# A change to a kernel

A Trainium2 kernel in Tile for eight cores. Each change is traced through the code before it is run; then its result is given, and at the end why.

## The reference

~~~python
import numpy as np
import jax
import jax.numpy as jnp
def _softmax(x, axis=-1):
    return jax.nn.softmax(x, axis=axis)
def _gelu(x):
    return jax.nn.gelu(x, approximate=True)
def _silu(x):
    return jax.nn.silu(x)
def _sigmoid(x):
    return jax.nn.sigmoid(x)
def _layernorm(x, axis=-1, eps=1e-05):
    m = jnp.mean(x, axis=axis, keepdims=True)
    v = jnp.var(x, axis=axis, keepdims=True)
    return (x - m) / jnp.sqrt(v + eps)
def _scatter_add(tgt, idx, src, axis=0):
    return tgt.at[idx].add(src)
def _segment_sum(src, seg, n):
    return jax.ops.segment_sum(src, seg, n)
kernel_name = 'mk_adj_preln_d2_adj_r2_f7a256'
def setup_float32(seed: int=0):
    np.random.seed(seed)
    _w = jnp.asarray
    def _rec_inputs():
        import jax
        import jax.numpy as jnp
        _gk = jax.random.key(0)
        x = 7.22e-05 + 1 * jax.random.normal(jax.random.fold_in(_gk, 1), (4096, 512), jnp.float32)
        _a = jax.random.bernoulli(jax.random.fold_in(_gk, 2), 0.00195312, (4096, 4096))
        _a = jnp.logical_or(_a, jnp.swapaxes(_a, -1, -2))
        _a = jnp.logical_or(_a, jnp.eye(4096, dtype=bool))
        _af = _a.astype(jnp.float32)
        adj = _af
        return (x, adj)
    x, adj = _rec_inputs()
    def _L0_gnn_setup():
        import jax, jax.numpy as jnp
        import numpy as np
        N = 4096
        D = 512
        key = jax.random.key(0)
        ks = jax.random.split(key, 13)
        w_scale = 1.0 / np.sqrt(D)
        inp = {'query': jax.random.normal(ks[0], (N, D), dtype=jnp.float32), 'key': jax.random.normal(ks[1], (N, D), dtype=jnp.float32), 'value': jax.random.normal(ks[2], (N, D), dtype=jnp.float32), 'adj_matrix': jax.random.randint(ks[3], (N, N), 0, 2).astype(jnp.float32), 'Wq': jax.random.normal(ks[4], (D, D), dtype=jnp.float32) * w_scale, 'bq': jax.random.normal(ks[5], (D,), dtype=jnp.float32) * 0.01, 'Wk': jax.random.normal(ks[6], (D, D), dtype=jnp.float32) * w_scale, 'bk': jax.random.normal(ks[7], (D,), dtype=jnp.float32) * 0.01, 'Wv': jax.random.normal(ks[8], (D, D), dtype=jnp.float32) * w_scale, 'bv': jax.random.normal(ks[9], (D,), dtype=jnp.float32) * 0.01, 'Wm': jax.random.normal(ks[10], (D, D), dtype=jnp.float32) * w_scale, 'bm': jax.random.normal(ks[11], (D,), dtype=jnp.float32) * 0.01}
        return inp
    _L0_gnn_all = _L0_gnn_setup()
    _L0_gnn_in = {k: v for k, v in _L0_gnn_all.items() if k in ('key', 'value', 'Wq', 'bq', 'Wk', 'bk', 'Wv', 'bv', 'Wm', 'bm')}
    del _L0_gnn_all
    def _L1_gnn_setup():
        import jax, jax.numpy as jnp
        import numpy as np
        N = 4096
        IN_FEATURES = 512
        OUT_FEATURES = 512
        key = jax.random.key(0)
        k_x, k_adj, k_w, k_b = jax.random.split(key, 4)
        x = jax.random.normal(k_x, (N, IN_FEATURES), dtype=jnp.float32)
        adj = jax.random.uniform(k_adj, (N, N), dtype=jnp.float32)
        stdv = 1.0 / np.sqrt(OUT_FEATURES)
        weight = jax.random.uniform(k_w, (IN_FEATURES, OUT_FEATURES), dtype=jnp.float32, minval=-stdv, maxval=stdv)
        bias = jax.random.uniform(k_b, (OUT_FEATURES,), dtype=jnp.float32, minval=-stdv, maxval=stdv)
        return {'x': x, 'adj': adj, 'weight': weight, 'bias': bias}
    _L1_gnn_all = _L1_gnn_setup()
    _L1_gnn_in = {k: v for k, v in _L1_gnn_all.items() if k in ('weight', 'bias')}
    del _L1_gnn_all
    return {'x': x, 'adj': adj, 'L0_gnn_key': _L0_gnn_in['key'], 'L0_gnn_value': _L0_gnn_in['value'], 'L0_gnn_Wq': _L0_gnn_in['Wq'], 'L0_gnn_bq': _L0_gnn_in['bq'], 'L0_gnn_Wk': _L0_gnn_in['Wk'], 'L0_gnn_bk': _L0_gnn_in['bk'], 'L0_gnn_Wv': _L0_gnn_in['Wv'], 'L0_gnn_bv': _L0_gnn_in['bv'], 'L0_gnn_Wm': _L0_gnn_in['Wm'], 'L0_gnn_bm': _L0_gnn_in['bm'], 'L1_gnn_weight': _L1_gnn_in['weight'], 'L1_gnn_bias': _L1_gnn_in['bias']}
def reference_float32(x, adj, L0_gnn_key, L0_gnn_value, L0_gnn_Wq, L0_gnn_bq, L0_gnn_Wk, L0_gnn_bk, L0_gnn_Wv, L0_gnn_bv, L0_gnn_Wm, L0_gnn_bm, L1_gnn_weight, L1_gnn_bias):
    import jax
    import jax.numpy as jnp
    def _L0_gnn_ref(query, key, value, adj_matrix, Wq, bq, Wk, bk, Wv, bv, Wm, bm):
        import jax, jax.numpy as jnp
        import numpy as np
        N = 4096
        D = 512
        q = query @ Wq.T + bq
        k = key @ Wk.T + bk
        v = value @ Wv.T + bv
        scale = q.shape[0] ** 0.5
        scores = jnp.einsum('nd,md->nm', q, k) / scale
        adj_scores = scores * adj_matrix
        adj_scores = jnp.where(jnp.abs(adj_scores) < 1e-05, -1000000000.0, adj_scores)
        prob = jax.nn.softmax(adj_scores, axis=-1)
        x = jnp.einsum('nm,md->nd', prob, v)
        return x @ Wm.T + bm
    def _L1_gnn_ref(x, adj, weight, bias):
        import jax, jax.numpy as jnp
        import numpy as np
        N = 4096
        IN_FEATURES = 512
        OUT_FEATURES = 512
        support = jnp.matmul(x, weight)
        output = jnp.matmul(adj, support)
        return output + bias
    h = jnp.maximum(_layernorm(x, axis=-1), 0.0)
    x = x + _L0_gnn_ref(h, L0_gnn_key, L0_gnn_value, adj, L0_gnn_Wq, L0_gnn_bq, L0_gnn_Wk, L0_gnn_bk, L0_gnn_Wv, L0_gnn_bv, L0_gnn_Wm, L0_gnn_bm)
    h = jnp.maximum(_layernorm(x, axis=-1), 0.0)
    x = x + _L1_gnn_ref(h, adj, L1_gnn_weight, L1_gnn_bias)
    return x
_drawn_inputs = setup_float32
def setup_float32(seed=0):
    import zlib
    import numpy as np
    out = dict(_drawn_inputs(seed))
    spreads = {}
    factors = {'L0_gnn_bq': 64.0,
     'L0_gnn_bk': 64.0,
     'L0_gnn_bv': 5.008,
     'L0_gnn_bm': 4.352,
     'L1_gnn_bias': 8.0}
    for name, (base, spread) in spreads.items():
        noise = np.random.default_rng([zlib.crc32(name.encode()), seed]).standard_normal(out[name].shape)
        drawn = base * np.exp(spread * noise) if base else spread * noise
        out[name] = jnp.asarray(drawn.astype(out[name].dtype))
    for name, factor in factors.items():
        out[name] = (out[name] * factor).astype(out[name].dtype)
    return out
def setup_inputs():
    return {k: jnp.asarray(v).astype(jnp.bfloat16) for k, v in setup_float32(0).items()}
def reference(**inputs):
    out = reference_float32(**{k: v.astype(jnp.float32) for k, v in inputs.items()})
    return jax.tree.map(lambda v: v.astype(jnp.bfloat16), out)
~~~

## The kernel

This version passes the check below.

~~~python
from contextlib import ExitStack
import concourse.bass as bass
import concourse.tile as tile
from concourse import mybir
from concourse.masks import make_identity
from concourse.replica_groups import PhysicalAddress, get_dma_mask_from_physical, logical_to_physical_core_id
BF = mybir.dt.bfloat16
F32 = mybir.dt.float32
U32 = mybir.dt.uint32
U16 = mybir.dt.uint16
ALU = mybir.AluOpType
ACT = mybir.ActivationFunctionType
E = mybir.EngineType
GROUPS = [list(range(8))]
DOWN = 1e-9
S0 = DOWN / 64.0
THR = 1e-5 * DOWN
def input_shard_spec():
    cores = ("core_a", "core_b", "hbm")
    return {"L0_gnn_Wm": (cores, None), "L0_gnn_bm": (cores,)}
def kernel(tc, ins, outs):
    nc = tc.nc
    x_d, adj_d = ins["x"], ins["adj"]
    out_d = outs[0]
    pid = nc.partition_id()
    def rows(ap):
        return ap.rearrange("(p i t) d -> t p i d", p=128, i=8)
    with (
        tc.tile_pool(name="const", bufs=1) as const,
        tc.tile_pool(name="big", bufs=1) as big,
        tc.psum_pool(name="psA", bufs=4) as psA,
        tc.psum_pool(name="psV", bufs=2) as psV,
        tc.psum_pool(name="psT", bufs=2) as psT,
        ExitStack() as ctx,
    ):
        ctx.enter_context(tc.manual_schedule(engines={E.PE, E.SP, E.Activation, E.DVE, E.Pool}))
        keyT = [big.tile([128, 8, 512], BF, name=f"keyT{q}", offset=q * 8192) for q in range(4)]
        val = [big.tile([128, 8, 2, 512], BF, name=f"val{h}", offset=32768 + h * 16384) for h in range(2)]
        warm = const.tile([128, 512], BF, name="lb")
        nc.vector.memset(warm[:], 0.0)
        ident = const.tile([128, 128], BF, name="ident")
        make_identity(nc, ident[:])
        mhalf = const.tile([128, 4], F32, name="mhalf")
        nc.gpsimd.memset(mhalf[:], -0.5)
        qkT = const.tile([128, 4, 512], BF, name="qkT")
        xb = const.tile([128, 4, 512], BF, name="xb")
        wl = const.tile([128, 4, 512], BF, name="wl")
        W2g = const.tile([128, 8, 320], BF, name="W2g")
        bvB = const.tile([128, 4, 128], BF, name="bvB")
        bm_l = const.tile([128, 64], BF, name="bm_l")
        c_s = const.tile([128, 4], F32, name="c_s")
        bqk_s = const.tile([128, 4], F32, name="bqk_s")
        def mm(ps, lhsT, rhs, start, stop):
            nc.tensor.matmul(ps, lhsT, rhs, start=start, stop=stop)
        evac_n = [0]
        def evac(out, in_):
            evac_n[0] += 1
            if evac_n[0] % 2:
                nc.scalar.copy(out, in_)
            else:
                nc.vector.tensor_copy(out, in_)
        def transposes(src):
            ps = psT.tile([128, 512], BF, name="tp")
            for a in range(4):
                nc.tensor.transpose(ps[:, a * 128 : a * 128 + 128], src[:, a * 128 : a * 128 + 128], ident[:])
            return ps
        work = ctx.enter_context(tc.tile_pool(name="work", bufs=2))
        av = rows(adj_d)
        def load_adj(t):
            a = work.tile([128, 4096], BF, name="adj", bufs=4)
            nc.sync.dma_start(a[:].unsqueeze(1), av[t, :, bass.ds(pid, 1), :])
            return a
        def load_val(h, r=slice(0, 8)):
            nc.sync.dma_start(
                val[h][:, r], ins["L0_gnn_value"].rearrange("(p h r u) d -> h p r u d", p=128, h=2, u=2)[h, :, r]
            )
        wm = const.tile([64, 512], BF, name="wm")
        wmT = const.tile([128, 4, 64], BF, name="wmT")
        w2l = const.tile([128, 320], BF, name="w2l")
        wv = wl
        vecs = const.tile([128, 3, 4], BF, name="vecs")
        lb = warm
        def load_adjq(t):
            a = work.tile([128, 4, 1024], BF, name="adj", bufs=4)
            for q in range(4):
                nc.sync.dma_start(
                    a[q * 32 : q * 32 + 32, :, :].unsqueeze(2),
                    av[t, :, bass.ds(pid, 1), q * 1024 : q * 1024 + 1024].rearrange("(b j) i m -> j b i m", b=4),
                )
            return a
        def transpose_adj(a, dst):
            d = dst[:].rearrange("p r b f -> p r (b f)").bitcast(U32).rearrange("p r (b n) -> p r b n", b=4)
            for bn in range(4):
                nc.vector.transpose(d[:, :, bn, :], a[:, bn, :].bitcast(U32).rearrange("p (j r) -> p r j", r=16))
        chains = []
        open_cc = []
        def tick():
            for c in list(chains):
                c[0] -= 1
                if c[0] == 0:
                    try:
                        c[0] = next(c[1])
                    except StopIteration:
                        chains.remove(c)
        mx, w, ds, nmx, rden = {}, {}, {}, {}, {}
        open_q = []
        exps = []
        trs = []
        def finish_quarter(mid=None):
            if not open_q:
                if mid:
                    mid()
                return
            t, q, w_, mk = open_q.pop()
            nc.vector.tensor_scalar(mk[:], mk[:], THR, None, ALU.is_lt)
            if mid:
                mid()
            nc.vector.tensor_tensor_reduce(
                w_[:], w_[:], mk[:], 1.0 / DOWN, -3.0e38, ALU.subtract, ALU.max, mx[t][:, q : q + 1]
            )
            if q == 3:
                nmx[t] = work.tile([128, 1], F32, name="nmx", bufs=4)
                nc.vector.tensor_reduce(nmx[t][:], mx[t][:], mybir.AxisListType.X, ALU.max, negate=True)
                ds[t] = work.tile([128, 4], F32, name="ds", bufs=4)
                exps.extend((t, k) for k in range(4))
        def exponentials(n):
            for t, q in exps[:n]:
                nc.scalar.activation(w[t][q][:], w[t][q][:], ACT.Exp, bias=nmx[t][:], accum_out=ds[t][:, q : q + 1])
            trs.extend(exps[:n])
            del exps[:n]
        def shuffles(n):
            for t, q in trs[:n]:
                tp = work.tile([128, 512], U32, name="tpq", bufs=4)
                nc.vector.transpose(
                    tp[:].rearrange("p (n r) -> p r n", r=16), w[t][q][:].bitcast(U32).rearrange("p (j r) -> p r j", r=16)
                )
                for bn in range(4):
                    (nc.sync, nc.gpsimd)[bn % 2].dma_start(
                        PTs[t % 2][q * 32 : q * 32 + 32, bn, :].bitcast(U32), tp[bn * 32 : bn * 32 + 32, :]
                    )
                if q == 3:
                    den = work.tile([128, 1], F32, name="den")
                    nc.vector.tensor_reduce(den[:], ds[t][:], mybir.AxisListType.X, ALU.add)
                    rden[t] = work.tile([128, 1], F32, name="rden", bufs=4)
                    nc.vector.reciprocal(rden[t][:], den[:])
            del trs[:n]
        def dve_magnitude(t, q):
            return t > 0 and q % 2 or (t, q) == (0, 0)
        def scores(t, q):
            a = adjs[t]
            if q == 0:
                mx[t] = work.tile([128, 4], F32, name="mx", bufs=4)
                w[t] = []
            t1 = work.tile([128, 1024], BF, name="t1", bufs=3)
            for c in range(2):
                ps = psA.tile([128, 512], F32, name="sc")
                for kb in range(4):
                    mm(
                        ps[:],
                        qkT[:, kb, t * 128 : t * 128 + 128],
                        keyT[q][:, 4 * c : 4 * c + 4, kb * 128 : kb * 128 + 128],
                        kb == 0,
                        kb == 3,
                    )
                nc.scalar.activation(t1[:, c * 512 : c * 512 + 512], ps[:], ACT.Identity, bias=c_s[:, t : t + 1])
            if open_q and not dve_magnitude(*open_q[0][:2]):
                nc.scalar.activation(open_q[0][3][:], open_q[0][2][:], ACT.Abs)
            shuffles(2)
            exponentials(2)
            w_ = work.tile([128, 1024], BF, name="w", bufs=6)
            n = 512 if (t, q) == (0, 0) else 1024
            for i in range(0, 1024, n):
                nc.vector.tensor_tensor(w_[:, i : i + n], t1[:, i : i + n], a[:, q * 1024 + i : q * 1024 + i + n], ALU.mult)
            mk = work.tile([128, 1024], BF, name="mk")
            def magnitude():
                if dve_magnitude(t, q):
                    nc.vector.tensor_scalar(mk[:].bitcast(U16), w_[:].bitcast(U16), 0x7FFF, None, ALU.bitwise_and)
            finish_quarter(magnitude)
            open_q.append((t, q, w_, mk))
            w[t].append(w_)
            if (t, q) == (0, 0):
                finish_quarter()
        with tc.tile_pool(name="head", bufs=1) as hp:
            cc = ctx.enter_context(ExitStack())
            ccA = cc.enter_context(
                tc.collective(replica_groups=GROUPS, shared_outs=[k[:] for k in keyT] + [W2g[:]], sems=5)
            )
            def bcast(sem, dst, src):
                inc = ccA.remote_dma_broadcast_einops(dst, src, remote_sem=ccA.sems[sem], repeat="R p f -> S p R f")
                ccA.wait_inc(ccA.sems[sem], inc, acquire=[dst])
            wq = hp.tile([128, 4, 512], BF, name="wq")
            wk = hp.tile([128, 4, 512], BF, name="wk")
            nc.scalar.dma_start(wq[:], ins["L0_gnn_Wq"].rearrange("(p k) d -> p k d", p=128))
            nc.sync.dma_start(
                xb[:].unsqueeze(1), x_d.rearrange("(p i t) d -> p i t d", p=128, i=8)[:, bass.ds(pid, 1), :, :]
            )
            nc.sync.dma_start(wk[:], ins["L0_gnn_Wk"].rearrange("(p k) d -> p k d", p=128))
            kt = hp.tile([128, 1, 4, 512], BF, name="kt")
            nc.sync.dma_start(
                kt[:], ins["L0_gnn_key"].rearrange("(q i k) d -> k i q d", q=4, i=8)[:, bass.ds(pid, 1), :, :]
            )
            for n, b in enumerate(["L0_gnn_bq", "L0_gnn_bk", "L0_gnn_bv"]):
                nc.scalar.dma_start(vecs[:, n, :], ins[b].rearrange("(p k) -> p k", p=128))
            adjs = [load_adj(0)]
            ps = psA.tile([128, 512], F32, name="sc")
            for k in range(15):
                mm(ps[:], warm[:, 0:128], warm[:], True, True)
            st = hp.tile([128, 4, 6], F32, name="st")
            mv = hp.tile([128, 4, 2], F32, name="mv")
            for t in range(4):
                nc.vector.bn_stats(st[:, t, :], xb[:, t, :])
            for t in range(4):
                nc.vector.bn_aggr(mv[:, t, :], st[:, t, :])
            ve = hp.tile([128, 4], F32, name="ve")
            nc.vector.tensor_scalar(ve[:], mv[:, :, 1], 1e-5, None, ALU.add)
            rs = hp.tile([128, 4], F32, name="rs")
            nc.gpsimd.tensor_tensor(rs[:], ve[:], mhalf[:], ALU.pow)
            nm = hp.tile([128, 4], F32, name="nm")
            nc.vector.scalar_tensor_tensor(nm[:], mv[:, :, 0], -1.0, rs[:], ALU.mult, ALU.mult)
            h = []
            for t in range(4):
                h_ = hp.tile([128, 512], BF, name=f"h{t}")
                nc.vector.tensor_scalar(h_[:], xb[:, t, :], rs[:, t : t + 1], nm[:, t : t + 1], ALU.mult, ALU.add)
                h.append(h_)
            u_b = hp.tile([128, 4], BF, name="u_b")
            psu = psV.tile([128, 512], F32, name="pv")
            def weights_bias(g, w_):
                for a in range(4):
                    for k in range(4):
                        mm(
                            psu[:, g * 4 + a : g * 4 + a + 1],
                            w_[:, k, a * 128 : a * 128 + 128],
                            vecs[:, g, k : k + 1],
                            k == 0,
                            k == 3,
                        )
            weights_bias(1, wq)
            nc.gpsimd.tensor_copy(bvB[:], vecs[:, 2, :].unsqueeze(2).to_broadcast([128, 4, 128]))
            bB = hp.tile([128, 4, 128], BF, name="bB")
            hT = hp.tile([128, 4, 512], BF, name="hT")
            M = hp.tile([128, 4, 512], BF, name="M")
            kTl = []
            def weights_product(a):
                ps = psA.tile([128, 512], F32, name="sc")
                for k in range(4):
                    mm(ps[:], wq[:, k, a * 128 : a * 128 + 128], wk[:, k, :], k == 0, k == 3)
                nc.scalar.copy(M[:, a, :], ps[:])
            def send_keys(a):
                ps = transposes(kt[:, 0, a, :])
                k_ = hp.tile([128, 512], BF, name=f"kTl{a}")
                nc.scalar.copy(k_[:], ps[:])
                bcast(a, keyT[a][:], k_[:])
                kTl.append(k_)
            def transpose_h(t):
                ps = transposes(h[t][:])
                nc.vector.tensor_scalar(
                    hT[:, :, t * 128 : t * 128 + 128], ps[:].rearrange("p (a n) -> p a n", a=4), 0.0, None, ALU.max
                )
            weights_product(0)
            send_keys(0)
            weights_product(1)
            send_keys(1)
            weights_product(2)
            transpose_h(0)
            transpose_h(1)
            weights_product(3)
            transpose_h(2)
            transpose_h(3)
            send_keys(2)
            for kb in range(4):
                if kb == 3:
                    psc = psV.tile([128, 512], F32, name="pv")
                    for k in range(4):
                        mm(psc[:, 0:4], bB[:, k, :], vecs[:, 1, k : k + 1].to_broadcast([128, 4]), k == 0, False)
                    for t in range(4):
                        for a in range(4):
                            mm(
                                psc[:, t : t + 1],
                                hT[:, a, t * 128 : t * 128 + 128],
                                u_b[:, a : a + 1],
                                False,
                                t == 3 and a == 3,
                            )
                    nc.vector.tensor_scalar(c_s[:], psc[:, 0:4], S0, None, ALU.mult)
                ps = psA.tile([128, 512], F32, name="sc")
                for a in range(4):
                    mm(ps[:], M[:, a, kb * 128 : kb * 128 + 128], hT[:, a, :], a == 0, a == 3)
                if kb == 0:
                    weights_bias(0, wk)
                    nc.vector.tensor_scalar(bqk_s[:], psu[:, 0:4], S0, None, ALU.mult)
                    nc.vector.tensor_copy(u_b[:], psu[:, 4:8])
                    nc.vector.tensor_copy(bB[:], vecs[:, 0, :].unsqueeze(2).to_broadcast([128, 4, 128]))
                if kb % 2:
                    nc.vector.tensor_scalar(qkT[:, kb, :], ps[:], S0, bqk_s[:, kb : kb + 1], ALU.mult, ALU.add)
                else:
                    nc.scalar.activation(qkT[:, kb, :], ps[:], ACT.Identity, bias=bqk_s[:, kb : kb + 1], scale=S0)
                if kb == 0:
                    send_keys(3)
            nc.scalar.copy(wm[0:1, 0:2], kTl[3][0:1, 0:2])
            nc.sync.dma_start(wm[:], ins["L0_gnn_Wm"][:, :])
            nc.sync.dma_start(wv[:], ins["L0_gnn_Wv"].rearrange("(p k) d -> p k d", p=128))
            nc.sync.dma_start(lb[:], ins["L1_gnn_bias"].rearrange("(a p) -> a p", a=1).to_broadcast([128, 512]))
            nc.sync.dma_start(bm_l[:], ins["L0_gnn_bm"].rearrange("(a p) -> a p", a=1).to_broadcast([128, 64]))
            adjs.append(load_adj(1))
            load_val(0)
            adjs.append(load_adj(2))
            load_val(1, slice(0, 4))
            scores(0, 0)
        mid = ctx.enter_context(tc.tile_pool(name="mid", bufs=1, reuse_waits="tile"))
        PTs = [mid.tile([128, 4, 1024], BF, name=f"PT{t}") for t in range(2)]
        SUP = [mid.tile([128, 8, 512], BF, name=f"sup{t}") for t in range(2)]
        adjT = [mid.tile([128, 16, 4, 64], BF, name=f"adjT{t}") for t in range(2)]
        pv_ps = {}
        def attend(t, k):
            if k == 0:
                pv_ps[t] = psV.tile([128, 512], F32, name="pv")
            P4 = PTs[t % 2][:].rearrange("p b (n r u) -> p (b n) r u", r=16, u=2)
            for i in range(8 * k, 8 * k + 8):
                r, u = divmod(i, 2)
                for a in range(4):
                    c = slice(a * 128, a * 128 + 128)
                    mm(pv_ps[t][:, c], val[r // 8][:, r % 8, u, c], P4[:, :, r, u], i == a == 0, i == 31 and a == 3)
        def chain(t, pace):
            oT = work.tile([128, 512], BF, name="oT", bufs=1)
            nc.scalar.copy(oT[:], pv_ps[t][:])
            yield pace[0]
            def bank():
                return psV.tile([128, 512], F32, name="pv") if t == 3 else psA.tile([128, 512], F32, name="sc")
            ps = bank()
            for a in range(4):
                mm(ps[:], oT[:, a * 128 : a * 128 + 128], W2g[:, :, a * 64 : a * 64 + 64], a == 0, a == 3)
            x1 = work.tile([128, 512], F32, name="x1", bufs=1)
            nc.vector.scalar_tensor_tensor(x1[:], ps[:], rden[t][:], xb[:, t, :], ALU.mult, ALU.add)
            st = work.tile([128, 6], F32, name="ln_st")
            nc.vector.bn_stats(st[:], x1[:])
            mv = work.tile([128, 2], F32, name="ln_mv")
            nc.vector.bn_aggr(mv[:], st[:])
            ve = work.tile([128, 1], F32, name="ln_ve")
            nc.vector.tensor_scalar(ve[:], mv[:, 1:2], 1e-5, None, ALU.add)
            ng = work.tile([128, 1], F32, name="ln_ng")
            nc.vector.tensor_scalar(ng[:], mv[:, 0:1], -1.0, None, ALU.mult)
            rs = work.tile([128, 1], F32, name="ln_rs")
            nc.gpsimd.tensor_tensor(rs[:], ve[:], mhalf[:, 0:1], ALU.pow)
            nm = work.tile([128, 1], F32, name="ln_nm")
            nc.gpsimd.tensor_tensor(nm[:], ng[:], rs[:], ALU.mult)
            h2 = work.tile([128, 512], BF, name="h2", bufs=1)
            nc.scalar.activation(h2[:], x1[:], ACT.Relu, bias=nm[:], scale=rs[:])
            nc.gpsimd.tensor_tensor(xb[:, t, :], x1[:], lb[:], ALU.add)
            yield pace[1]
            pt = transposes(h2[:])
            h2T = work.tile([128, 512], BF, name="h2T", bufs=1)
            nc.scalar.copy(h2T[:], pt[:])
            yield pace[2]
            ps2 = bank()
            for a in range(4):
                mm(ps2[:], h2T[:, a * 128 : a * 128 + 128], wl[:, a, :], a == 0, a == 3)
            sl = work.tile([128, 512], BF, name="supl")
            nc.scalar.copy(sl[:], ps2[:])
            cc, dst = open_cc[0], SUP[t]
            inc = cc.remote_dma_broadcast_einops(dst[:], sl[:], remote_sem=cc.sems[t % 2], repeat="R p f -> S p R f")
            cc.wait_inc(cc.sems[t % 2], inc, acquire=[dst[:]])
        def start_chain(*args):
            c = chain(*args)
            chains.append([next(c), c])
        def gather(t, n, c=slice(0, 512), ps=None):
            rr, u = divmod(t, 2)
            v = adjT[n][:].rearrange("p r b (n u) -> p r (b n) u", u=2)
            for R in range(8):
                mm(ps or acc[n][:, c], v[:, 2 * R + rr, :, u], SUP[t][:, R, c], t == R == 0, t == 3 and R == 7)
        for q in range(1, 4):
            scores(0, q)
        ps = psT.tile([128, 512], BF, name="tp")
        for k in range(4):
            nc.tensor.transpose(
                ps[:, k * 64 : k * 64 + 64], wm[:].rearrange("o (p k) -> o p k", k=4)[:, :, k], ident[0:64, 0:64]
            )
        nc.scalar.copy(wmT[:], ps[:, 0:256].rearrange("p (k o) -> p k o", k=4))
        scores(1, 0)
        scores(1, 1)
        scores(1, 2)
        scores(1, 3)
        scores(2, 0)
        ps = psV.tile([128, 512], F32, name="pv")
        for a in range(4):
            for k in range(4):
                mm(ps[:, a * 64 : a * 64 + 64], wv[:, k, a * 128 : a * 128 + 128], wmT[:, k, :], k == 0, k == 3)
        for k in range(4):
            mm(ps[:, 256:320], bvB[:, k, :], wmT[:, k, :], k == 0, k == 3)
        nc.scalar.copy(w2l[:, 0:256], ps[:, 0:256])
        nc.vector.tensor_tensor(w2l[:, 256:320], ps[:, 256:320], bm_l[:], ALU.add)
        bcast(4, W2g[:], w2l[:])
        cc.close()
        load_val(1, slice(4, 8))
        adjs.append(load_adj(3))
        with tc.collective(replica_groups=GROUPS, shared_outs=[SUP[0][:], SUP[1][:]], sems=2) as cc:
            scores(2, 1)
            scores(2, 2)
            attend(0, 0)
            attend(0, 1)
            scores(2, 3)
            aq0 = load_adjq(0)
            nc.sync.dma_start(wl[:], ins["L1_gnn_weight"].rearrange("(k p) d -> p k d", p=128))
            for t in range(4):
                nc.gpsimd.tensor_tensor(
                    xb[:, t, :].rearrange("p (R c) -> p R c", R=8),
                    xb[:, t, :].rearrange("p (R c) -> p R c", R=8),
                    W2g[:, :, 256:320],
                    ALU.add,
                )
            attend(0, 2)
            scores(3, 0)
            attend(0, 3)
            open_cc[:] = [cc]
            start_chain(0, [7, 2, 1])
            scores(3, 1)
            tick()
            attend(1, 0)
            tick()
            scores(3, 2)
            aq1 = load_adjq(1)
            tick()
            attend(1, 1)
            tick()
            scores(3, 3)
            finish_quarter()
            aq2 = load_adjq(2)
            aq3 = load_adjq(3)
            tick()
            attend(1, 2)
            tick()
            attend(1, 3)
            start_chain(1, [2, 2, 1])
            exponentials(2)
            tick()
            for t in (2, 3):
                SUP.append(big.tile([128, 8, 512], BF, name=f"sup{t}", offset=(t - 2) * 8192))
                adjT.append(big.tile([128, 16, 4, 64], BF, name=f"adjT{t}", offset=t * 8192))
            exponentials(2)
            shuffles(2)
            attend(2, 0)
            tick()
            shuffles(2)
            attend(2, 1)
            transpose_adj(aq0, adjT[0])
            tick()
            transpose_adj(aq1, adjT[1])
            attend(2, 2)
            tick()
            attend(2, 3)
            tick()
            start_chain(2, [1, 2, 1])
            attend(3, 0)
            tick()
            transpose_adj(aq2, adjT[2])
            transpose_adj(aq3, adjT[3])
            attend(3, 1)
            tick()
        FIN = [big.tile([128, 8, 512], BF, name=f"fin{n}", offset=32768 + n * 8192) for n in range(4)]
        with tc.collective(replica_groups=GROUPS, shared_outs=[SUP[2][:], SUP[3][:]], sems=2) as cc:
            open_cc[:] = [cc]
            for k in range(2, 4):
                attend(3, k)
                tick()
            start_chain(3, [1, 2, 1])
            acc = [psA.tile([128, 512], F32, name="sc") for _ in range(4)]
            for t in range(2):
                for n in range(4):
                    gather(t, n, slice(0, 256 if n == 3 else 512))
                    tick()
            assert not chains
        ov = rows(out_d)
        pieces = [(n, slice(0, 512)) for n in range(3)] + [(3, slice(0, 256)), (3, slice(256, 512))]
        with tc.collective(replica_groups=GROUPS, shared_outs=[f[:] for f in FIN], sems=len(pieces)) as cc:
            for n, c in pieces:
                if c.start:
                    ps = psV.tile([128, 512], F32, name="pv")[:, c]
                    for t in range(4):
                        gather(t, n, c, ps)
                else:
                    ps = acc[n][:, c]
                    gather(2, n, c)
                    gather(3, n, c)
                nc.vector.tensor_tensor(xb[:, n, c], ps, xb[:, n, c], ALU.add)
            for arm in tc.SwitchCoreId([E.Pool, E.SP], n=256):
                rank = arm.logical % 8
                first = arm.logical - rank
                dst = logical_to_physical_core_id(first, arm.node_id_4)
                pa = PhysicalAddress.from_phys(dst, node_id=arm.node_id_4)
                arrivals = sum(
                    get_dma_mask_from_physical(logical_to_physical_core_id(first + r, arm.node_id_4), dst).bit_count()
                    for r in range(1, 8)
                )
                if not rank:
                    cc.wait_entry_barrier(synchronizes=[])
                for (n, c), sem in zip(pieces, cc.sems):
                    if rank:
                        cc.remote_dma(
                            FIN[n][:, rank, c],
                            xb[:, n, c],
                            remote_sem=sem,
                            pid=pa.pnc,
                            routing_id=pa.rid,
                            dma_engine_mask=get_dma_mask_from_physical(arm.pa.phys, dst),
                        )
                    else:
                        nc.sync.dma_start(ov[n, :, 0, c], xb[:, n, c])
                        cc.wait_inc(sem, arrivals, acquire=[FIN[n][:, 1:8, c]])
                        nc.sync.dma_start(ov[n, :, 1:8, c], FIN[n][:, 1:8, c])
~~~

## The check

Each version is built for the chip and then run in the instruction-level simulator with its race detector on. The run must end, and the outputs must be finite and agree with the reference within bounds. A version can fail by a data race, a semaphore race, a deadlock, NaN or inf, wrong values, a read of memory that it has not written, or a refusal by the build. The simulator fills memory that was never written with NaN and refuses most reads of bytes that still belong to an earlier tile. Tile gives a tile its slot at its first write; tiles of one tag take their slots in the order in which the code first writes them, while other ready work may be reordered; a deadlock over slots is found when the kernel is built. The race detector takes semaphore waits and drains, with what follows from them, as order. Queue order serves between TensorE's matmuls and transposes, except in the row-tile case below; on another engine it does not order a compute instruction's write after an earlier compute instruction's read, whatever the distance. It also counts as data races, when nothing orders them, two engines on one PSUM bank and 32-partition quadrant, reads included; two matmuls from different row tiles of one tiling mode into one bank and quadrant; and two Pool instructions in which different Q7 cores both read or both write the same 16 partitions, the cores being counted from each operand's start partition. A wait on an engine's compute instruction covers its earlier compute instructions. Most reads of SBUF or PSUM bytes last written under another tensor's name are refused, padding included.

## Change 1, to the kernel above

~~~diff
--- before.py
+++ after.py
@@ -136,7 +136,7 @@
                 )
                 for bn in range(4):
                     (nc.sync, nc.gpsimd)[bn % 2].dma_start(
-                        PTs[t % 2][q * 32 : q * 32 + 32, bn, :].bitcast(U32), tp[bn * 32 : bn * 32 + 32, :]
+                        PTs[t % 3][q * 32 : q * 32 + 32, bn, :].bitcast(U32), tp[bn * 32 : bn * 32 + 32, :]
                     )
                 if q == 3:
                     den = work.tile([128, 1], F32, name="den")
@@ -307,21 +307,23 @@
             load_val(1, slice(0, 4))
             scores(0, 0)
         mid = ctx.enter_context(tc.tile_pool(name="mid", bufs=1, reuse_waits="tile"))
-        PTs = [mid.tile([128, 4, 1024], BF, name=f"PT{t}") for t in range(2)]
+        PTs = [mid.tile([128, 4, 1024], BF, name=f"PT{t}") for t in range(3)]
         SUP = [mid.tile([128, 8, 512], BF, name=f"sup{t}") for t in range(2)]
-        adjT = [mid.tile([128, 16, 4, 64], BF, name=f"adjT{t}") for t in range(2)]
+        adjT = [
+            PTs[t][:].rearrange("p b n -> p (b n)").rearrange("p (r b f) -> p r b f", r=16, b=4) for t in (1, 2)
+        ]
         pv_ps = {}
         def attend(t, k):
             if k == 0:
                 pv_ps[t] = psV.tile([128, 512], F32, name="pv")
-            P4 = PTs[t % 2][:].rearrange("p b (n r u) -> p (b n) r u", r=16, u=2)
+            P4 = PTs[t % 3][:].rearrange("p b (n r u) -> p (b n) r u", r=16, u=2)
             for i in range(8 * k, 8 * k + 8):
                 r, u = divmod(i, 2)
                 for a in range(4):
                     c = slice(a * 128, a * 128 + 128)
                     mm(pv_ps[t][:, c], val[r // 8][:, r % 8, u, c], P4[:, :, r, u], i == a == 0, i == 31 and a == 3)
         def chain(t, pace):
-            oT = work.tile([128, 512], BF, name="oT", bufs=1)
+            oT = work.tile([128, 512], BF, name="oT", bufs=2)
             nc.scalar.copy(oT[:], pv_ps[t][:])
             yield pace[0]
             def bank():
@@ -329,7 +331,7 @@
             ps = bank()
             for a in range(4):
                 mm(ps[:], oT[:, a * 128 : a * 128 + 128], W2g[:, :, a * 64 : a * 64 + 64], a == 0, a == 3)
-            x1 = work.tile([128, 512], F32, name="x1", bufs=1)
+            x1 = work.tile([128, 512], F32, name="x1", bufs=2)
             nc.vector.scalar_tensor_tensor(x1[:], ps[:], rden[t][:], xb[:, t, :], ALU.mult, ALU.add)
             st = work.tile([128, 6], F32, name="ln_st")
             nc.vector.bn_stats(st[:], x1[:])
@@ -343,12 +345,12 @@
             nc.gpsimd.tensor_tensor(rs[:], ve[:], mhalf[:, 0:1], ALU.pow)
             nm = work.tile([128, 1], F32, name="ln_nm")
             nc.gpsimd.tensor_tensor(nm[:], ng[:], rs[:], ALU.mult)
-            h2 = work.tile([128, 512], BF, name="h2", bufs=1)
+            h2 = work.tile([128, 512], BF, name="h2", bufs=2)
             nc.scalar.activation(h2[:], x1[:], ACT.Relu, bias=nm[:], scale=rs[:])
             nc.gpsimd.tensor_tensor(xb[:, t, :], x1[:], lb[:], ALU.add)
             yield pace[1]
             pt = transposes(h2[:])
-            h2T = work.tile([128, 512], BF, name="h2T", bufs=1)
+            h2T = work.tile([128, 512], BF, name="h2T", bufs=2)
             nc.scalar.copy(h2T[:], pt[:])
             yield pace[2]
             ps2 = bank()
@@ -396,10 +398,8 @@
             scores(2, 1)
             scores(2, 2)
             attend(0, 0)
+            scores(2, 3)
             attend(0, 1)
-            scores(2, 3)
-            aq0 = load_adjq(0)
-            nc.sync.dma_start(wl[:], ins["L1_gnn_weight"].rearrange("(k p) d -> p k d", p=128))
             for t in range(4):
                 nc.gpsimd.tensor_tensor(
                     xb[:, t, :].rearrange("p (R c) -> p R c", R=8),
@@ -407,24 +407,25 @@
                     W2g[:, :, 256:320],
                     ALU.add,
                 )
+            scores(3, 0)
             attend(0, 2)
-            scores(3, 0)
+            scores(3, 1)
+            aq0 = load_adjq(0)
+            nc.sync.dma_start(wl[:], ins["L1_gnn_weight"].rearrange("(k p) d -> p k d", p=128))
             attend(0, 3)
             open_cc[:] = [cc]
-            start_chain(0, [7, 2, 1])
-            scores(3, 1)
-            tick()
-            attend(1, 0)
-            tick()
+            start_chain(0, [6, 2, 2])
             scores(3, 2)
             aq1 = load_adjq(1)
             tick()
-            attend(1, 1)
+            attend(1, 0)
             tick()
             scores(3, 3)
             finish_quarter()
             aq2 = load_adjq(2)
             aq3 = load_adjq(3)
+            tick()
+            attend(1, 1)
             tick()
             attend(1, 2)
             tick()
@@ -443,10 +444,10 @@
             attend(2, 1)
             transpose_adj(aq0, adjT[0])
             tick()
+            attend(2, 2)
+            tick()
+            attend(2, 3)
             transpose_adj(aq1, adjT[1])
-            attend(2, 2)
-            tick()
-            attend(2, 3)
             tick()
             start_chain(2, [1, 2, 1])
             attend(3, 0)
~~~

### Trace

1. The hunks, in order.
- `shuffles`: the DMA target goes from `PTs[t % 2]` to `PTs[t % 3]`.
- `mid` pool: `PTs` grows to three tiles. `adjT[0]` and `adjT[1]` stop being tiles and become views of `PTs[1]` and `PTs[2]`.
- `attend`: reads `PTs[t % 3]`.
- `chain`: tags `oT`, `x1`, `h2`, `h2T` go from one slot to two.
- Middle section: `attend(0,*)` and `attend(1,*)` move later among the `scores`. `aq0` and the `wl` load move after `scores(3, 1)`. Chain 0's pace becomes [6, 2, 2].
- Tail: `transpose_adj(aq1, adjT[1])` moves from before `attend(2, 2)` to after `attend(2, 3)`.

2. View shape. `PTs[t]` is [128, 4, 1024] bf16, 4096 elements or 8192 bytes per partition. `"p (r b f) -> p r b f"` with r=16, b=4 gives f=64, the old adjT shape [128, 16, 4, 64]. `transpose_adj` takes `dst[:]`, merges b and f, bitcasts to U32 (128 words per r) and splits into b=4, n=32. The four `bn` trips write all 16 × 4 × 32 = 2048 words, the whole tile. `gather` reads through `adjT[n][:]`, so under the same tensor (PT1 or PT2) that DVE wrote. The rule on bytes last written under another name is not met.

3. When is each PT written? Number the scores calls s = 4t+q. At s=0 the quarter is finished at once; at s=4 quarter 3 is finished and `exps` gets t=0. s=5 runs exponentials (0,0),(0,1); s=6 shuffles those two and runs (0,2),(0,3); s=7 shuffles the rest. Likewise t=1 is queued at s=8 and shuffled at s=10 and 11. t=2 is queued at s=12 and shuffled at s=14 and 15. t=3 is queued by the extra `finish_quarter()` and shuffled by the two explicit `shuffles(2)` around `attend(2, 0)`. The order of scores calls is unchanged, so `w` (six slots), `tpq`, `mx`, `ds` and `nmx` follow the old cadence.

4. Does any `attend` read a PT before all four quarters are written in the code? `attend(0, 0)` stands after scores(2,2), s=10; t=0 was complete at s=7. `attend(1, 0)` stands after scores(3,2), s=14; t=1 was complete at s=11. `attend(2, 0)` stands after s=15, which emitted (2,2) and (2,3). `attend(3, 0)` stands after the second explicit `shuffles(2)`. All closed.

5. Is any PT overwritten too early? t=3 writes `PTs[0]` after `attend(0, 3)`, which stands before scores(3,2). `adjT[0]` = `PTs[1]` is written after `attend(2, 1)`, and `attend(1, 3)` is earlier still. `adjT[1]` = `PTs[2]` is written by `transpose_adj(aq1, ...)`, now after `attend(2, 3)`, the last reader of PT2. Had that line stayed put, attend(2,2) would have read adjacency; the move closes it. These are tile accesses with recorded dependencies, so DVE gets a wait on PE, and PE had waited on the DMAs.

6. Can these waits form a cycle? DVE at `transpose_adj(aq1)` waits for PE's attend(2,3). Ahead of it PE has attend(2,2) and chain 0's and chain 1's h2 transposes, which need h2 (ACT, Pool), fed by DVE work already emitted, and psT slots, freed by ACT copies already emitted. DVE work after the transpose is only chain 2's, which PE needs later. No cycle.

7. Chain ticks. `start_chain(0, [6, 2, 2])` sets 6. Ticks after aq1, attend(1,0), aq3, attend(1,1) and attend(1,2) leave 5, 4, 3, 2, 1. `start_chain(1, [2, 2, 1])` follows; the next tick takes chain 0 to 0 (projection, h2; count 2) and chain 1 to 1. The tick after attend(2,0): chain 0 to 1, chain 1 runs its projection, count 2. After attend(2,1) and aq0: chain 0 transposes h2, count 2; chain 1 to 1. After attend(2,2): chain 0 to 1, chain 1 transposes, count 1. After attend(2,3) and aq1: both reach 0, chain 0 broadcasts SUP[0] on sem 0, then chain 1 SUP[1] on sem 1. Both lie inside the first collective.

8. Chain 2 then starts with 1. The tick after attend(3,0) runs its projection (count 2), the tick after attend(3,1) leaves 1. In the second collective attend(3,2)'s tick transposes, and attend(3,3)'s tick broadcasts SUP[2] with sem 0 of the new collective. Chain 3 runs over the first four gather ticks: projection after the first, 1 after the second, transposes after the third, broadcast after the fourth. `assert not chains` holds.

9. Slots in the chain. The overlap of step 7 has at most two live `oT`, `x1`, `h2` or `h2T`, and two slots now exist. Chain 2's `oT` takes chain 0's slot, whose reader is long emitted. For `pv` (two banks): the W2 product, pv_ps[0], pv_ps[1], pv_ps[2], pv_ps[3] in that order; pv_ps[2] is first written at attend(2,0), after chain 0's `oT` copy, and pv_ps[3] after chain 1's copy. `supl` has two slots and the two simultaneous sends use them; chain 2 takes chain 0's after its send.

10. The `adj` tag, four slots: aq0 reuses adjs[0] (last read s=3), aq1 adjs[1], aq2 adjs[2] (last read s=11), aq3 adjs[3], last read at scores(3,3), emitted before aq3. `wl` is loaded after the W2 product read `wv`, the same tile, and long before chain 0's last stage. Closed.

11. Memory. `mid` goes from 48 KiB to 40 KiB; `work` grows by 1+2+1+1 = 5 KiB. The head pool is about 29.5 KiB (wq, wk, kt, h, hT, M and kTl at 4 KiB each, bB at 1 KiB, small tiles), still below 40. The total therefore shrinks by 3 KiB. Does moving PT2 and SUP over other head bytes matter? If the pool is laid out in code order, PT2 lies over hT and M, and SUP[0] over M and kTl. kTl is the source of the key broadcasts. PT2 is first written at s=14. SUP is offered to other cores by a collective entered after `cc.close()` of the first, and `reuse_waits="tile"` makes new tiles wait on the old ones. How the entry barrier folds in that wait is not printed, but SUP already lay over head tiles before.

12. The Pool adds of `W2g` into `xb` stand after `cc.close()` and before every chain's read of `xb[:, t, :]`. Their position relative to scores(3,0) touches no other xb reader. Engine legality is unchanged: DVE transposes SBUF to SBUF, PE reads SBUF.

13. Forecast: no fault found. The riskiest new access is DVE's write of adjacency into PT2, closed by placing `transpose_adj(aq1, adjT[1])` after `attend(2, 3)`; for PT1, `attend(1, 3)` precedes. The remaining doubt is the changed overlay of SUP on head tiles and the two back-to-back broadcasts. A pass is expected.

Verdict before the run: it passes the check (chance of passing: 86 in 100).

### Result

The version passed the check.

## Why change 1 passed

A near version gave wrong values:

~~~text
AssertionError: relative error 7.766169e-02 > 2e-2
assert 0.07766169308850494 < 0.02
~~~

From that version to this one:

~~~diff
--- before.py
+++ after.py
@@ -445,8 +445,8 @@
             transpose_adj(aq0, adjT[0])
             tick()
+            attend(2, 2)
+            tick()
+            attend(2, 3)
             transpose_adj(aq1, adjT[1])
-            attend(2, 2)
-            tick()
-            attend(2, 3)
             tick()
             start_chain(2, [1, 2, 1])
~~~

The riskiest edit makes `adjT[1]` a view of `PTs[2]`, which still holds the unnormalised softmax weights that `attend(2, k)` multiplies with the values. Two kinds of order matter. Tile adds the waits, so the DVE write cannot overtake an earlier PE read. It keeps the order of the code, however: a read placed after the write gets the new data.

In the passing version `attend(2, 2)` and `attend(2, 3)` stand before `transpose_adj(aq1, adjT[1])`, so the last read of `PTs[2]` comes first. In the near version the transpose precedes both calls. They then multiply the adjacency pattern, instead of those weights, for i from 16 to 31, half of the 32 steps of the accumulation for row tile 2. Every access is ordered, every byte written and finite, and the view belongs to the same tensor, so only the comparison fails: `relative error 7.766169e-02 > 2e-2`.

The other view is safe: `adjT[0]` lies on `PTs[1]`, and `attend(1, 3)` precedes `transpose_adj(aq0, adjT[0])`. `PTs[0]` gets tile 3 only after `attend(0, 3)`. In the kernel before the change `adjT[1]` was a tile of its own, so the early transpose harmed nothing there. The rule comes from the code's order and Tile's dependency tracking.

On a chip. No chip run of this version is shown, and a pass in the simulator leaves that open.

The trace in hindsight. The forecast was right. Step 5 decided it: it named the hazard on `PTs[2]` and predicted that with the line left in place `attend(2, 2)` "would have read adjacency"; the near run fits this.

Step 1 says "`attend(0,*)` and `attend(1,*)` move later among the `scores`". In fact `attend(0, 0)` stays between `scores(2, 2)` and `scores(2, 3)`, and `attend(1, 2)` and `attend(1, 3)` still follow `scores(3, 3)`.

Step 6 says "DVE work after the transpose is only chain 2's". In fact the transposes of `aq2` and `aq3`, chain 3's work and the final adds also follow.

Step 11 rested on unprinted pool layout and entry-barrier code; the pass settles that doubt, and the one about two adjacent broadcasts, in the simulator only.

To carry over. When a separate tile becomes a view of a buffer that is still being consumed, find the buffer's last read in code order and check that the view's first write stands after it; automatic waits do not repair a wrong order.
